# Modulated transformer block: eight linear-attention layers, then top-two mixture of experts

A Trainium2 kernel in raw Bass, and a series of changes to it. Each change is traced through the code, then its result is given.

The tokens are split into four chunks of 512, and eight layers of elementwise linear attention and feed-forward give 32 items that pass through a software pipeline of slots; a slot handles item `s` at its first stage and items `s - 1`, `s - 2` and `s - 3` at later ones. Each engine runs its own program: the tensor engine does matmuls and transposes into eight PSUM banks, the scalar engine evaluates Exp, Ln, Gelu and affine steps, the vector engine does statistics, products and routing, and Pool does residual adds and powers. Slots 3 to 30 run in a loop, the others are unrolled, and two drain slots `NI` and `NI + 1` overlap the start of the second half. That half normalizes and modulates the result, scores eight experts, keeps two per token, and runs two shared and eight routed units, with weights and activations of the gate and up products split into high and low parts from the third unit of the first chunk on. Every hand-over between engines, and every reuse of a bank or buffer by another engine, is ordered by a counting semaphore.

## The inputs

The reference program's inputs, by name, type and shape:

~~~text
L0_attn_x: float32 [8, 256, 128]
L0_attn_Wq: float32 [8, 128, 128]
L0_attn_bq: float32 [8, 128]
L0_attn_Wk: float32 [8, 128, 128]
L0_attn_bk: float32 [8, 128]
L0_attn_Wv: float32 [8, 128, 128]
L0_attn_bv: float32 [8, 128]
L0_attn_Wo: float32 [8, 128, 128]
L0_attn_bo: float32 [8, 128]
L0_attn_ln1_s: float32 [8, 128]
L0_attn_ln1_b: float32 [8, 128]
L0_attn_Wf1: float32 [8, 128, 512]
L0_attn_bf1: float32 [8, 512]
L0_attn_Wf2: float32 [8, 512, 128]
L0_attn_bf2: float32 [8, 128]
L0_attn_ln2_s: float32 [8, 128]
L0_attn_ln2_b: float32 [8, 128]
L0_ffn_router_w: float32 [128, 8]
L0_ffn_gate_w: float32 [8, 128, 128]
L0_ffn_up_w: float32 [8, 128, 128]
L0_ffn_down_w: float32 [8, 128, 128]
L0_ffn_shared_gate_w: float32 [128, 256]
L0_ffn_shared_up_w: float32 [128, 256]
L0_ffn_shared_down_w: float32 [256, 128]
L0_c: float32 [8, 128]
L0_wmod: float32 [128, 768]
~~~

## The kernel

This version passes the check below. Parts that the changes do not touch are left out, as marked.

~~~python
import math
from contextlib import ExitStack
import concourse.bass as bass
from concourse import mybir
ALU = mybir.AluOpType
ACT = mybir.ActivationFunctionType
F32 = mybir.dt.float32
F32R = mybir.dt.float32r
BF16 = mybir.dt.bfloat16
AX_X = mybir.AxisListType.X
P = 128
NB, L, D = 8, 256, 128
LAYERS, F = 8, 512
E = 8
G = 512
CH = NB * L // G
HB = G // L
T = G // P
FJ = F // P
NI = LAYERS * CH
SHARED = 2
U = SHARED + E
FIRST = 2
EPS_LN, EPS_Z, EPS_MOD = 1e-6, 1e-6, 1e-5
LN_SET = "natural_log_exp_and_others"
def adaln_block(nc, x, w_qkv, w_o, w_f1, w_f2, v_a, v_bo, v_ln1, v_bf1, v_bf2, v_ln2, c_t, w_mod,
                w_router, w_unit, ident_in, select_in, lower_in, out):
    with ExitStack() as ctx:
        def sb(name, shape, dt=F32):
            return ctx.enter_context(nc.sbuf_tensor(name, shape, dt))
        def sem(name):
            return ctx.enter_context(nc.semaphore(name))
# ... lines 33 to 88 left out
        su = [sb(f"su{i}", [P, G]) for i in range(2)]
        sc = [sb(f"sc{i}", [P, G]) for i in range(3)]
        sc_hi = [sb(f"sc_hi{i}", [P, G], F32R) for i in range(2)]
        sc_lo = [sb(f"sc_lo{i}", [P, G], F32R) for i in range(2)]
        yf = sb("yf", [P, G])
        ot = [sb(f"ot{i}", [P, T, D]) for i in range(2)]
        bank = [ctx.enter_context(nc.psum_tensor(f"bank{i}", [P, G], F32)) for i in range(8)]
        ps_k, ps_q, ps_v, ps_f0, ps_f1, ps_b, ps_d, ps_y = bank
        ps_ff = [ps_f0, ps_f1, ps_y, ps_k]
        gate_bank, up_bank = [ps_k, ps_f1], [ps_b, ps_f0]
        def gates(i):
            return gate_bank[i % 2] if i else ps_v
        ld = {k: sem(f"ld_{k}") for k in ("const", "mod", "moe", "wqkv", "va", "wo", "vbo", "vln1",
                                          "wf1", "vbf1", "wf2", "vbf2", "vln2")}
        ld["x0"] = [sem(f"ld_x0_{c}") for c in range(CH)]
        consts_set, padded = sem("consts_set"), sem("padded")
        silu_c, mod_mm, mod_copied, mod_done = sem("silu_c"), sem("mod_mm"), sem("mod_copied"), sem("mod_done")
        ga_parts = sem("ga_parts")
        k_mm, q_mm, v_mm = sem("k_mm"), sem("q_mm"), sem("v_mm")
        ek_ready, eq_ready = sem("ek_ready"), sem("eq_ready")
        bk1_ready, elu_q, kpos_ready = sem("bk1_ready"), sem("elu_q"), sem("kpos_ready")
        mk_ready, k_ready, mq_ready, q_ready = sem("mk_ready"), sem("k_ready"), sem("mq_ready"), sem("q_ready")
        rk_ready, kv_ready, nck_ready = sem("rk_ready"), sem("kv_ready"), sem("nck_ready")
        lden_ready, dd_ready, v_ready = sem("lden_ready"), sem("dd_ready"), sem("v_ready")
        wo_mm, g1_ready, y1_ready = sem("wo_mm"), sem("g1_ready"), sem("y1_ready")
        ff1_mm, h_ready, ff2_mm, g2_ready, y2_ready = (sem("ff1_mm"), sem("h_ready"), sem("ff2_mm"),
                                                       sem("g2_ready"), sem("y2_ready"))
        x2_ready, x_ready = sem("x2_ready"), sem("x_ready")
        to_tm = {k: sem(f"to_tm{k}") for k in "BDF"}
        bn_done = {k: sem(f"bn_done{k}") for k in "IBDF"}
# ... lines 119 to 122 left out
        to_fm = {k: sem(f"to_fm{k}") for k in "IBDF"}
        zf_ready, x_new, hf_ready = sem("zf_ready"), sem("x_new"), sem("hf_ready")
        moe_consts, score_mm = sem("moe_consts"), sem("score_mm")
        lg_ready, ex_ready = sem("lg_ready"), sem("ex_ready")
        rt = sem("rt")
# ... lines 128 to 137 left out
        def buf(k, n):
            return f"F{n % 2}" if k == "F" else f"I{n}" if k == "I" else k
        def rows_of(k, n):
            return hf[n][:].rearrange("p (t d) -> p t d", t=T) if k == "I" else xh[k][:]
        def half(ap, h):
            return ap[:, h * L:(h + 1) * L]
        def has(n):
            return not isinstance(n, int) or 0 <= n < NI
        def wait(eng, s, value):
            if not isinstance(value, int) or value > 0:
                eng.wait_ge(s, value)
        def routed(i):
            return i // U * E + max(i % U - SHARED, 0)
        def run(extra, place):
            if extra and place in extra:
                extra[place]()
        def splits(i):
            return min(max(i - FIRST, 0), CH * U - FIRST - 2)
        def unit_done(eng, i):
            if i % U >= SHARED:
                eng.wait_ge(sc_ready, routed(i) + 1)
            else:
                eng.wait_ge(su_ready, i + 1)
        def slots(eng, one_slot, extra=None):
            one_slot(0, 0, 0, extra)
            for s in range(1, CH - 1):
                one_slot(s, s % CH, s // CH)
            with eng.Fori(0, LAYERS - 1) as i:
                for j in range(CH):
                    s = CH - 1 + j
                    one_slot(i * CH + s, s % CH, i + s // CH)
            one_slot(NI - 1, CH - 1, LAYERS - 1)
        block = ctx.enter_context(nc.Block())
        @block.sync
        def _(sp):
            for c in range(CH):
                x0_rows = x0[:, c, :, :].rearrange("p (h j) d -> p h j d", h=HB)
                sp.dma_start(x0_rows, x_rows[:, c]).then_inc(ld["x0"][c], 16)
                if c == 0:
                    sp.dma_start(ident[:], ident_in).then_inc(ld["const"], 16)
            def layer_loads(l, first):
                if not first:
                    sp.wait_ge(v_mm, CH * l)
                    sp.dma_start(wqkv[:], w_qkv[l]).then_inc(ld["wqkv"], 16)
                    sp.wait_ge(kv_ready, CH * l)
                    sp.wait_ge(elu_q, CH * l)
                    sp.wait_ge(bk1_ready, l)
                    sp.dma_start(va[:], v_a[l]).then_inc(ld["va"], 16)
                if not first:
                    sp.wait_ge(wo_mm, CH * l)
                sp.dma_start(wo[:], w_o[l]).then_inc(ld["wo"], 16)
                if not first:
                    sp.wait_ge(g1_ready, CH * l)
                sp.dma_start(vbo[:], v_bo[l]).then_inc(ld["vbo"], 16)
                if not first:
                    sp.wait_ge(x2_ready, HB * CH * l)
                sp.dma_start(vln1[:], v_ln1[l]).then_inc(ld["vln1"], 16)
                if not first:
                    sp.wait_ge(ff1_mm, FJ * CH * l)
# ... lines 197 to 209 left out
            layer_loads(0, True)
            sp.dma_start(wr[:], w_router).then_inc(ld["moe"], 16)
            sp.dma_start(sel32[:], select_in).then_inc(ld["moe"], 16)
            sp.dma_start(lower[:], lower_in).then_inc(ld["moe"], 16)
            for u in range(U):
                sp.dma_start(wu[:, u], w_unit[:, u]).then_inc(ld["moe"], 16)
            with sp.Fori(1, LAYERS) as l:
                layer_loads(l, False)
# ... lines 218 to 223 left out
        MOE_LOADS = 16 * (3 + U)
        ORDER = list(range(FIRST, U)) + list(range(FIRST))
        @block.tensor
        def _(pe):
            def transposes(out_bank, src, done):
                for j in range(T):
                    t = src[:, j, :] if len(src.shape) == 3 else src[:, j * P:(j + 1) * P]
                    mm = nc.tensor.transpose(out_bank[:, j * P:(j + 1) * P], t, ident[:])
                mm.then_inc(done, 1)
            pe.wait_ge(ld["const"], 16)
            pe.wait_ge(ld["mod"], 32)
            pe.wait_ge(silu_c, 1)
            for m in range(6):
                mm = nc.tensor.matmul(ps_y[:, m * NB:(m + 1) * NB], wmod[:, m * D:(m + 1) * D], sct[:],
                                      start=True, stop=True)
            mm.then_inc(mod_mm, 1)
            def keep_awake(n, out_bank):
                for _ in range(n):
                    nc.tensor.transpose(out_bank[:, 0:P], ident[:], ident[:])
            def first_to_fm(c):
                pe.wait_ge(normed["I"], c + 1)
                transposes([ps_f0, ps_f1, ps_b, ps_d][c], rows_of("I", c), to_fm["I"])
            def rest_to_fm():
                for c in range(1, CH):
                    first_to_fm(c)
            first_to_fm(0)
            def slot(s, c, l, extra=None):
                a, b, f, d = s, s - 1, s - 2, s - 3
                if has(a):
                    pe.wait_ge(x_ready, a + 1)
                    if c == 0:
                        pe.wait_ge(ld["wqkv"], 4 * a + 16)
                    if has(a - 3):
                        pe.wait_ge(h_ready, 4 * (a - 3) + 4)
                    elif has(a - 1):
                        pe.wait_ge(k_ready, a)
                    nc.tensor.matmul(ps_k[:], wqkv[:, 0:P], xs[c][:], start=True, stop=True).then_inc(k_mm, 1)
                    if has(a - 1):
                        pe.wait_ge(elu_q, a)
                    nc.tensor.matmul(ps_q[:], wqkv[:, P:2 * P], xs[c][:], start=True, stop=True).then_inc(q_mm, 1)
                    if has(a - 1):
                        pe.wait_ge(kv_ready, a)
                    nc.tensor.matmul(half(ps_v, 0), wqkv[:, 2 * P:3 * P], half(xs[c], 0), start=True, stop=True)
                if has(f):
# ... lines 268 to 273 left out
                def last_norm_to_tm():
                    pe.wait_ge(y2_ready, d + 1)
                    pe.wait_ge(x_ready, d + CH)
                    transposes(ps_d, y2, to_tm["D"])
                if has(d) and has(b):
                    last_norm_to_tm()
                def ff1(j):
                    if j == 0:
                        wait(pe, g2_ready, f)
                        if isinstance(f, int) and f == 0:
                            pe.wait_ge(mod_copied, 1)
                        if (c - 2) % CH == 0:
                            pe.wait_ge(ld["wf1"], 4 * f + 16)
                    if j == 3:
                        pe.wait_ge(k_ready, a + 1 if has(a) else NI)
                        if not has(a):
                            pe.wait_ge(h_ready, 4 * f)
                    if j == 0:
                        for h in range(HB):
                            pe.wait_ge(x2_ready, HB * f + h + 1)
                            mm = nc.tensor.matmul(half(ps_ff[0], h), wf1[:, 0:P], half(x2[(c - 2) % CH], h),
                                                  start=True, stop=True)
                    else:
                        mm = nc.tensor.matmul(ps_ff[j][:], wf1[:, j * P:(j + 1) * P], x2[(c - 2) % CH][:],
                                              start=True, stop=True)
                    mm.then_inc(ff1_mm, 1)
                def ff2(j):
                    if j == 0 and (c - 2) % CH == 0:
                        pe.wait_ge(ld["wf2"], 4 * f + 16)
                    pe.wait_ge(h_ready, 4 * f + j + 1)
                    mm = nc.tensor.matmul(ps_f0[:], wf2[:, j, :], hid[:, j, :], start=(j == 0), stop=(j == FJ - 1))
                    if j == FJ - 1:
                        mm.then_inc(ff2_mm, 1)
                if has(f):
                    ff1(0)
                    ff1(1)
                    ff1(2)
                    if not has(a):
                        ff1(3)
                if has(b):
                    pe.wait_ge(v_ready, b + 1)
                    if (c - 1) % CH == 0:
                        pe.wait_ge(ld["wo"], 4 * b + 16)
                    wait(pe, x2_ready, HB * b)
                    if isinstance(b, int) and b == 0:
                        pe.wait_ge(x_ready, CH)
                    nc.tensor.matmul(ps_b[:], wo[:], vt[(c - 1) % CH][:], start=True, stop=True).then_inc(wo_mm, 1)
                if has(d) and not has(b):
                    last_norm_to_tm()
                run(extra, "before ff2")
                if has(f):
                    ff2(0)
                    if has(a):
                        ff1(3)
                run(extra, "middle")
                if has(f):
                    ff2(1)
                if has(b):
                    pe.wait_ge(y1_ready, b + 1)
                    transposes(ps_b, y1, to_tm["B"])
                if has(d):
                    pe.wait_ge(normed["D"], d + 1)
                    transposes(ps_d, xh["D"], to_fm["D"])
                if has(f):
                    ff2(2)
                    ff2(3)
            slots(pe, slot, {"middle": rest_to_fm})
            last = NI - 1
            def zf_to_tm(c):
                pe.wait_ge(zf_ready, c + 1)
                if c == 0:
                    pe.wait_ge(elu_q, NI)
                if c:
                    pe.wait_ge(lg_ready, c)
                if c > 2:
                    pe.wait_ge(ot_ready, c - 2)
                transposes(ps_q, zf, to_tm["F"])
            def norm_to_fm(c):
                pe.wait_ge(normed["F"], c + 1)
                if c == 0:
                    pe.wait_ge(kv_ready, NI)
                if c:
                    pe.wait_ge(cst_ready, c)
                if c == 2:
                    pe.wait_ge(x_ready, NI + CH)
                transposes(ps_v, xh["F"], to_fm["F"])
            def scores(c):
                pe.wait_ge(hf_ready, c + 1)
                pe.wait_ge(x_new, c + 1)
                if c > 1:
                    pe.wait_ge(ot_ready, c - 1)
                for j in range(T):
                    mm = nc.tensor.matmul(ps_q[:, j * E:(j + 1) * E], hf[c][:, j * P:(j + 1) * P], wr[:],
                                          start=True, stop=True)
                mm.then_inc(score_mm, 1)
            def weights_to_fm(c):
                pe.wait_ge(moe_consts, 1)
                pe.wait_ge(cs_ready, c + 1)
                pe.wait_ge(hf_ready, c + 1)
# ... lines 373 to 378 left out
            def last_to_tm():
                pe.wait_ge(y2_ready, NI)
                pe.wait_ge(hf_ready, 2)
                pe.wait_ge(cst_ready, 2)
                transposes(ps_v, y2, to_tm["D"])
            def last_to_fm():
                pe.wait_ge(normed["D"], NI)
                transposes(ps_v, xh["D"], to_fm["D"])
            def product(bank, i, m):
                c, u = divmod(i, U)
                if i < FIRST:
                    return nc.tensor.matmul(bank[:], wu[:, u, m, :], hf[0][:], start=True, stop=True)
                nc.tensor.matmul(bank[:], wu_hi[:, u, m, :], h_hi[c % 2][:], start=True, stop=False)
                nc.tensor.matmul(bank[:], wu_lo[:, u, m, :], h_hi[c % 2][:], start=False, stop=False)
                return nc.tensor.matmul(bank[:], wu_hi[:, u, m, :], h_lo[c % 2][:], start=False, stop=True)
            def gate(i):
                c, u = divmod(i, U)
                if i == 0:
                    pe.wait_ge(hf_ready, 1)
                if c == 0 and i >= FIRST:
                    pe.wait_ge(wu_hi_ready, i - FIRST + 1)
                    pe.wait_ge(wu_lo_ready, i - FIRST + 1)
                if c == 1 and u < FIRST:
                    pe.wait_ge(wu_hi_ready, U - FIRST + u + 1)
                    pe.wait_ge(wu_lo_ready, U - FIRST + u + 1)
                if i == FIRST or (c and u == 0):
                    pe.wait_ge(h_hi_ready, c + 1)
                    pe.wait_ge(h_lo_ready, c + 1)
                if i in (1, 2):
                    pe.wait_ge(h_ready, FJ * NI)
                if i >= 2:
                    pe.wait_ge(sg_ready, i - 1)
                product(gates(i), i, 0).then_inc(gate_mm, 1)
            def up(i):
                c, u = divmod(i, U)
                if i == 0:
                    pe.wait_ge(x2_ready, HB * NI)
                if i == 1:
                    pe.wait_ge(g2_ready, NI)
                if i >= 2:
                    pe.wait_ge(su_ready, i - 1)
                product(up_bank[i % 2], i, 1).then_inc(up_mm, 1)
# ... lines 421 to 437 left out
            def broadcast(i):
# ... lines 439 to 445 left out
                e = u - SHARED
                nc.tensor.matmul(ps_d[:], sel[:, e * P:(e + 1) * P], cst[c % 2][:],
                                 start=True, stop=True).then_inc(bc_mm, 1)
            def result_to_tm(c):
                pe.wait_ge(yf_ready, HB * (c + 1))
                pe.wait_ge(lg_ready, min(c + 2, CH))
                pe.wait_ge(x_new, min(c + 3, CH))
                if c:
                    pe.wait_ge(ot_ready, c)
                transposes(ps_q, yf, out_tm)
            def scores_0():
                pe.wait_ge(ld["moe"], MOE_LOADS)
                scores(0)
            def unit_0():
                gate(0)
                up(0)
            slot(NI, 0, LAYERS, {"start": lambda: zf_to_tm(0)})
            pe.wait_ge(kv_ready, NI)
            keep_awake(10, ps_v)
            norm_to_fm(0)
            pe.wait_ge(x_new, 1)
            keep_awake(9, ps_q)
            slot(NI + 1, 1, LAYERS, {"start": scores_0, "before ff2": unit_0})
            for i in range(CH * U):
                c, u = divmod(i, U)
                n = c + 1
                if u == 3 and n < CH:
                    zf_to_tm(n)
                if i == U + 2:
                    last_to_tm()
                if i:
                    gate(i)
                    up(i)
                    if u == 1:
# ... lines 480 to 496 left out
        def _(act):
            act.dma_start(ct[:], c_t).then_inc(ld["mod"], 16)
            act.dma_start(wmod[:], w_mod).then_inc(ld["mod"], 16)
            act.dma_start(wqkv[:], w_qkv[0]).then_inc(ld["wqkv"], 16)
            act.dma_start(va[:], v_a[0]).then_inc(ld["va"], 16)
            act.wait_ge(ld["mod"], 32)
            nc.scalar.activation(sct[:], ct[:], ACT.Silu).then_inc(silu_c, 1)
            act.wait_ge(mod_done, 1)
            def first_norm(c):
                act.wait_ge(to_fm["I"], c + 1)
                for h in range(HB):
                    b = c * HB + h
                    ev = nc.scalar.activation(half(xs[c], h), half([ps_f0, ps_f1, ps_b, ps_d][c], h), ACT.Identity,
                                              bias=mod[:, 0, b:b + 1], scale=m1[:, 0, b:b + 1])
                ev.then_inc(x_ready, 1)
            def rest_of_first_norm():
                for c in range(1, CH):
                    first_norm(c)
            first_norm(0)
            act.wait_ge(consts_set, 4)
            def slot(s, c, l, extra=None):
                a, b, f, d = s, s - 1, s - 2, s - 3
                if has(d):
                    act.wait_ge(ff2_mm, d + 1)
                    if (c - 3) % CH == 0:
                        act.wait_ge(ld["vbf2"], 4 * d + 16)
                    nc.scalar.activation(g2[:], ps_f0[:], ACT.Gelu_apprx_tanh, bias=vbf2[:, 0:1]).then_inc(g2_ready, 1)
                run(extra, "start")
                if (has(a) or has(b)) and not (isinstance(s, int) and s == 1):
                    nc.scalar.preload_act_table_set(LN_SET)
                if has(b):
                    act.wait_ge(q_ready, b + 1)
                    nc.scalar.activation(lden[:], qk[:], ACT.Ln, bias=c_eps[:, 0:1]).then_inc(lden_ready, 1)
                    act.wait_ge(lden_ready, b + 1)
                    nc.scalar.activation(dd[:], lden[:], ACT.Exp, bias=c_lneps[:, 0:1], scale=-1.0).then_inc(dd_ready, 1)
                if has(a):
                    act.wait_ge(k_mm, a + 1)
                    if c == 0:
                        act.wait_ge(ld["va"], 4 * a + 16)
                    nc.scalar.activation(ek[:], ps_k[:], ACT.Exp, bias=va[:, 0:1]).then_inc(ek_ready, 1)
                    act.wait_ge(q_mm, a + 1)
                    nc.scalar.activation(eq[:], ps_q[:], ACT.Exp, bias=va[:, 1:2]).then_inc(eq_ready, 1)
                for j in range(FJ):
                    if has(f):
                        act.wait_ge(ff1_mm, 4 * f + j + 1)
                        if j == 0 and (c - 2) % CH == 0:
                            act.wait_ge(ld["vbf1"], 4 * f + 16)
                        nc.scalar.activation(hid[:, j, :], ps_ff[j][:], ACT.Gelu_apprx_tanh,
                                             bias=vbf1[:, j:j + 1]).then_inc(h_ready, 1)
                    if j == 0:
                        run(extra, "after the first gelu")
                    if j == 0 and has(b):
                        act.wait_ge(wo_mm, b + 1)
                        if (c - 1) % CH == 0:
                            act.wait_ge(ld["vbo"], 4 * b + 16)
                        nc.scalar.activation(g1[:], ps_b[:], ACT.Gelu_apprx_tanh, bias=vbo[:, 0:1]).then_inc(g1_ready, 1)
                    if j == 1:
                        run(extra, "middle")
                    if j == 3:
                        run(extra, "before the last norm")
                    if j == 3 and has(d):
                        act.wait_ge(to_fm["D"], d + 1)
                        if (c - 3) % CH == 0:
                            act.wait_ge(ld["vln2"], 4 * d + 16)
                        nc.scalar.activation(xs[(c - 3) % CH][:], ps_d[:], ACT.Identity,
                                             bias=vln2[:, 1:2], scale=vln2[:, 0:1]).then_inc(x_ready, 1)
                run(extra, "end")
            slots(act, slot, {"middle": rest_of_first_norm})
            act.wait_ge(ld["moe"], MOE_LOADS)
            def second_norm(c):
                act.wait_ge(to_fm["F"], c + 1)
                for h in range(HB):
                    b = c * HB + h
                    ev = nc.scalar.activation(half(hf[c], h), half(ps_v, h), ACT.Identity,
                                              bias=mod[:, 3, b:b + 1], scale=m1[:, 1, b:b + 1])
                ev.then_inc(hf_ready, 1)
            def scaled(c):
                act.wait_ge(x_ready, NI + c + 1)
                if c:
                    act.wait_ge(to_tm["F"], c)
                for h in range(HB):
                    b = c * HB + h
                    z = nc.scalar.activation(half(zf, h), half(xs[c], h), ACT.Copy, scale=gt[:, 0, b:b + 1])
                z.then_inc(zf_ready, 1)
            def mixture_sum(c):
                act.wait_ge(down_mm, (c + 1) * U)
                if c:
                    act.wait_ge(out_tm, c)
                for h in range(HB):
                    b = c * HB + h
                    nc.scalar.activation(half(yf, h), half(ps_y, h), ACT.Copy,
                                         scale=gt[:, 1, b:b + 1]).then_inc(yf_ready, 1)
            def exponentials(c):
                act.wait_ge(lg_ready, c + 1)
                nc.scalar.activation(ex[:], lg[:], ACT.Exp).then_inc(ex_ready, 1)
            def weights(c):
                act.wait_ge(cst_mm, c + 1)
                if c >= 2:
                    act.wait_ge(bc_mm, (c - 1) * E)
                nc.scalar.activation(cst[c % 2][0:2 * E, :], ps_v[0:2 * E, :], ACT.Copy).then_inc(cst_ready, 1)
            def split_h_hi(n):
                act.wait_ge(hf_ready, n + 1)
                if n >= 2:
                    act.wait_ge(up_mm, (n - 1) * U)
                    act.wait_ge(h_lo_ready, n - 1)
                nc.scalar.activation(h_hi[n % 2][:], hf[n][:], ACT.Copy).then_inc(h_hi_ready, 1)
            def split_weights_hi(us):
                for u in us:
                    nc.scalar.activation(wu_hi[:, u, :, :], wu[:, u, :, :], ACT.Copy).then_inc(wu_hi_ready, 1)
            def first_scores():
                second_norm(0)
                split_h_hi(0)
                exponentials(0)
            scaled(0)
            slot(NI, 0, LAYERS, {"after the first gelu": lambda: split_weights_hi(ORDER[:3]),
                                "before the last norm": lambda: split_weights_hi(ORDER[3:5]),
                                "end": lambda: split_weights_hi(ORDER[5:7])})
            slot(NI + 1, 1, LAYERS, {"start": first_scores, "before the last norm": lambda: split_weights_hi(ORDER[7:])})
            act.wait_ge(ff2_mm, NI)
            nc.scalar.activation(g2[:], ps_f0[:], ACT.Gelu_apprx_tanh, bias=vbf2[:, 0:1]).then_inc(g2_ready, 1)
            for i in range(CH * U):
                c, u = divmod(i, U)
                n = c + 1
                act.wait_ge(gate_mm, i + 1)
                if i >= 2:
                    act.wait_ge(su_ready, i - 1)
                nc.scalar.activation(sg[i % 2][:], gates(i)[:], ACT.Silu).then_inc(sg_ready, 1)
                if splits(i) > splits(i - 1):
                    k = splits(i - 1)
                    unit_done(act, i - 1)
# ... lines 627 to 630 left out
                if i == U + 4:
                    act.wait_ge(to_fm["D"], NI)
                    nc.scalar.activation(xs[CH - 1][:], ps_v[:], ACT.Identity,
                                         bias=vln2[:, 1:2], scale=vln2[:, 0:1]).then_inc(x_ready, 1)
                if u == 6 and n < CH:
                    second_norm(n)
                    split_h_hi(n)
                if u == 1 and c:
# ... lines 639 to 647 left out
        def _(pool):
            nc.gpsimd.memset(sel[:].bitcast(F32), 0.0).then_inc(padded, 1)
            for i in range(2):
                nc.gpsimd.memset(cst[i][:].bitcast(F32), 0.0).then_inc(padded, 1)
            nc.gpsimd.memset(c_half[:], -0.5).then_inc(consts_set, 1)
            nc.gpsimd.memset(c_eps[:], EPS_Z).then_inc(consts_set, 1)
# ... lines 654 to 656 left out
            def rstd(k, n):
                pool.wait_ge(var_ready[k], n + 1)
                nc.gpsimd.tensor_tensor(rs[buf(k, n)][:], ve[buf(k, n)][:], c_half[:], ALU.pow).then_inc(rstd_ready[k], 1)
            for c in range(CH):
                rstd("I", c)
            def slot(s, c, l, extra=None):
                a, b, d = s, s - 1, s - 3
                if has(d):
                    pool.wait_ge(g2_ready, d + 1)
                    nc.gpsimd.tensor_tensor(y2[:], g2[:], x2[(c - 3) % CH][:], ALU.add).then_inc(y2_ready, 1)
                    rstd("D", d)
                if has(b):
                    pool.wait_ge(g1_ready, b + 1)
                    nc.gpsimd.tensor_tensor(y1[:], g1[:], xs[(c - 1) % CH][:], ALU.add).then_inc(y1_ready, 1)
                if has(a):
                    pool.wait_ge(elu_q, a + 1)
                    pool.wait_ge(k_ready, a + 1)
                    nc.gpsimd.tensor_tensor(kpos[:], ksum[:], c_tiny[:], ALU.add).then_inc(kpos_ready, 1)
                    for h in range(HB):
                        qh = nc.gpsimd.tensor_scalar(half(qk, h), half(elu_q_sb, h), 1.0, ksum[:, h:h + 1],
                                                     ALU.add, ALU.mult)
                    qh.then_inc(q_ready, 1)
                run(extra, "end")
                if has(b):
                    rstd("B", b)
            def split_weights_lo(us):
                for u in us:
                    pool.wait_ge(wu_hi_ready, ORDER.index(u) + 1)
                    nc.gpsimd.tensor_tensor(wu_lo[:, u, :, :], wu[:, u, :, :], wu_hi[:, u, :, :].bitcast(F32),
                                            ALU.subtract).then_inc(wu_lo_ready, 1)
# ... lines 687 to 693 left out
            def split_h(c):
                if c >= 2:
                    pool.wait_ge(up_mm, (c - 1) * U)
                pool.wait_ge(h_hi_ready, c + 1)
                nc.gpsimd.tensor_tensor(h_lo[c % 2][:], hf[c][:], h_hi[c % 2][:].bitcast(F32),
                                        ALU.subtract).then_inc(h_lo_ready, 1)
# ... lines 700 to 720 left out
        def _(dve):
# ... lines 722 to 739 left out
            def normalize(k, n, src):
                q = buf(k, n)
                dve.wait_ge(agg_done[k], 3 * n + 3)
                dve.wait_ge(rstd_ready[k], n + 1)
                for j in range(T):
                    ap = nc.vector.tensor_scalar(rows_of(k, n)[:, j, :], src[:, j, :], mean[q][:, j:j + 1], rs[q][:, j:j + 1],
                                                 ALU.subtract, ALU.mult)
                ap.then_inc(normed[k], 1)
            def tiles(ps):
                return ps[:].rearrange("p (t d) -> p t d", t=T)
            def modulation():
                dve.wait_ge(mod_mm, 1)
                nc.vector.tensor_copy(mod[:].rearrange("p m b -> p (m b)"), ps_y[:, 0:6 * NB]).then_inc(mod_copied, 1)
                dve.wait_ge(mod_copied, 1)
                for i, (cc, gg) in enumerate(((1, 2), (4, 5))):
                    nc.vector.tensor_scalar(m1[:, i, :], mod[:, cc, :], 1.0, None, ALU.add).then_inc(ga_parts, 1)
                    nc.vector.tensor_scalar(gsg[:, i, :], mod[:, gg, :], 0.0, 2.0, ALU.is_ge, ALU.mult).then_inc(ga_parts, 1)
                    nc.vector.scalar_tensor_tensor(out=gab[:, i, :], in0=mod[:, gg, :], scalar=-1.0, in1=mod[:, gg, :],
                                                   op0=ALU.mult, op1=ALU.max).then_inc(ga_parts, 1)
                dve.wait_ge(ga_parts, 6)
                nc.vector.tensor_scalar(gab[:], gab[:], 0.25, None, ALU.max).then_inc(ga_parts, 1)
                dve.wait_ge(ga_parts, 7)
                nc.vector.scalar_tensor_tensor(out=gt[:], in0=gsg[:], scalar=-1.0, in1=gab[:],
                                               op0=ALU.add, op1=ALU.mult).then_inc(mod_done, 1)
# ... lines 764 to 771 left out
            def slot(s, c, l, extra=None):
                a, b, f, d = s, s - 1, s - 2, s - 3
                if has(f):
                    dve.wait_ge(to_fm["B"], f + 1)
                    if (c - 2) % CH == 0:
                        dve.wait_ge(ld["vln1"], 4 * f + 16)
                    for h in range(HB):
                        nc.vector.tensor_scalar(half(x2[(c - 2) % CH], h), half(ps_b, h), vln1[:, 0:1], vln1[:, 1:2],
                                                ALU.mult, ALU.add).then_inc(x2_ready, 1)
                if has(b):
# ... lines 782 to 786 left out
                    vv.then_inc(v_ready, 1)
                run(extra, "before the last norm")
                if has(d):
                    dve.wait_ge(to_tm["D"], d + 1)
                    stats("D", d, tiles(ps_d), EPS_LN)
                if has(a):
                    if c == 0:
                        dve.wait_ge(ld["va"], 16 * l + 16)
                        nc.vector.tensor_scalar(bk1[:], va[:, 0:1], 1.0, None, ALU.add).then_inc(bk1_ready, 1)
                    dve.wait_ge(ek_ready, a + 1)
                    nc.vector.tensor_scalar(mk[:], ek[:], 1.0, None, ALU.min).then_inc(mk_ready, 1)
                    if c == 0:
                        dve.wait_ge(bk1_ready, l + 1)
                    dve.wait_ge(eq_ready, a + 1)
                    nc.vector.tensor_scalar(mq[:], eq[:], 1.0, -1.0, ALU.min, ALU.add).then_inc(mq_ready, 1)
                    dve.wait_ge(mk_ready, a + 1)
                    for h in range(HB):
                        kh = nc.vector.scalar_tensor_tensor(out=half(kk, h), in0=half(ps_k, h), scalar=bk1[:, 0:1],
                                                            in1=half(mk, h), op0=ALU.add, op1=ALU.max,
                                                            accum_out=ksum[:, h:h + 1])
                    kh.then_inc(k_ready, 1)
                run(extra, "within the last norm")
                if has(d):
                    normalize("D", d, tiles(ps_d))
                run(extra, "after the last norm")
                if has(a):
                    dve.wait_ge(mq_ready, a + 1)
                    nc.vector.scalar_tensor_tensor(out=elu_q_sb[:], in0=ps_q[:], scalar=va[:, 1:2], in1=mq[:],
                                                   op0=ALU.add, op1=ALU.max).then_inc(elu_q, 1)
                if has(b):
                    dve.wait_ge(to_tm["B"], b + 1)
                    stats("B", b, tiles(ps_b), EPS_LN)
                if has(a):
                    dve.wait_ge(k_ready, a + 1)
                    dve.wait_ge(v_mm, a + 1)
                    for h in range(HB):
                        kv = nc.vector.scalar_tensor_tensor(out=half(kv_full, h), in0=half(ps_v, h), scalar=va[:, 2:3],
                                                            in1=half(kk, h), op0=ALU.add, op1=ALU.mult,
                                                            accum_out=kvsum[:, h:h + 1])
                    kv.then_inc(kv_ready, 1)
                    dve.wait_ge(kpos_ready, a + 1)
                    nc.vector.reciprocal(rk[:], kpos[:]).then_inc(rk_ready, 1)
                run(extra, "within the first norm")
                if has(b):
                    normalize("B", b, tiles(ps_b))
                if has(a):
                    dve.wait_ge(kv_ready, a + 1)
                    dve.wait_ge(rk_ready, a + 1)
                    nc.vector.scalar_tensor_tensor(out=nck[:], in0=kvsum[:], scalar=-1.0, in1=rk[:],
                                                   op0=ALU.mult, op1=ALU.mult).then_inc(nck_ready, 1)
            slots(dve, slot)
            STEPS = 9
            def step(n, op):
                op.then_inc(rt, 1)
                dve.wait_ge(rt, n)
            def residual(c):
                dve.wait_ge(to_tm["F"], c + 1)
                nc.vector.tensor_tensor(x0[:, c], tiles(ps_q), x0[:, c], ALU.add).then_inc(x_new, 1)
            def residual_stats(c):
                dve.wait_ge(x_new, c + 1)
                stats("F", c, x0[:, c], EPS_MOD)
            def second_norm(c):
                if c:
                    dve.wait_ge(to_fm["F"], c)
                normalize("F", c, x0[:, c])
# ... lines 852 to 854 left out
            def v4(t):
                return t[:].rearrange("p t (a b) -> p t a b", a=E)
            def route_scores(c):
                n = STEPS * c
                dve.wait_ge(score_mm, c + 1)
                score = ps_q[:, 0:T * E].rearrange("p (t e) -> p t e", t=T)
                step(n + 1, nc.vector.tensor_reduce(mx[:], score, AX_X, ALU.max))
                nc.vector.tensor_tensor(lg[:], score, mx[:].unsqueeze(2).to_broadcast([P, T, E]),
                                        ALU.subtract).then_inc(lg_ready, 1)
                dve.wait_ge(lg_ready, c + 1)
                nc.vector.tensor_tensor(v4(cmp_gt), other, own, ALU.is_gt)
                step(n + 2, nc.vector.tensor_tensor(v4(cmp_eq), other, own, ALU.is_equal))
            def route_compare(c):
                n = STEPS * c
                step(n + 3, nc.vector.tensor_tensor(v4(cmp_lo), v4(cmp_eq), low, ALU.mult))
                step(n + 4, nc.vector.tensor_tensor(cmp_all[:], cmp_gt[:], cmp_lo[:], ALU.add))
            def route_ranks(c):
                n = STEPS * c
                step(n + 5, nc.vector.tensor_reduce(rank[:], v4(cmp_all), AX_X, ALU.add))
                dve.wait_ge(ex_ready, c + 1)
                step(n + 6, nc.vector.tensor_reduce(sm[:], ex[:], AX_X, ALU.add))
                nc.vector.reciprocal(rsm[:], sm[:])
                step(n + 7, nc.vector.scalar_tensor_tensor(out=comb[:], in0=rank[:], scalar=1.5, in1=ex[:],
                                                           op0=ALU.is_lt, op1=ALU.mult))
            def route_weights(c):
                n = STEPS * c
                step(n + 8, nc.vector.tensor_tensor(comb2[:], comb[:], rsm[:].unsqueeze(2).to_broadcast([P, T, E]),
                                                    ALU.mult))
                if c:
                    dve.wait_ge(cst_mm, c)
                step(n + 9, nc.vector.tensor_copy(cs[:, :, 0, :].bitcast(F32R), comb2[:]))
                nc.vector.tensor_tensor(cs[:, :, 1, :].bitcast(F32R), comb2[:], cs[:, :, 0, :],
                                        ALU.subtract).then_inc(cs_ready, 1)
            def result(c):
                dve.wait_ge(out_tm, c + 1)
                if c >= 2:
                    dve.wait_ge(stored[c % 2], 16 * (c // 2))
                nc.vector.tensor_tensor(ot[c % 2][:], tiles(ps_q), x0[:, c], ALU.add).then_inc(ot_ready, 1)
            def select_rounded():
                dve.wait_ge(ld["moe"], MOE_LOADS)
                dve.wait_ge(padded, 1)
                nc.vector.tensor_copy(sel[0:2 * E, :], sel32[0:2 * E, :]).then_inc(moe_consts, 1)
            def residual_0():
                residual(0)
                residual_stats(0)
            slot(NI, 0, LAYERS, {"within the last norm": select_rounded, "after the last norm": residual_0, "within the first norm": lambda: second_norm(0)})
            slot(NI + 1, 1, LAYERS, {"before the last norm": lambda: route_scores(0)})
            route_compare(0)
            route_ranks(0)
            route_weights(0)
            for i in range(CH * U):
                c, u = divmod(i, U)
                n = c + 1
                if n < CH:
                    if u == 3:
                        residual(n)
                    if u == 4:
                        residual_stats(n)
                    if u == 5:
                        second_norm(n)
                    if u == 8:
                        route_compare(n)
# ... lines 917 to 920 left out
                if i == U + 2:
                    dve.wait_ge(to_tm["D"], NI)
                    stats("D", NI - 1, tiles(ps_v), EPS_LN)
                if i == U + 3:
                    normalize("D", NI - 1, tiles(ps_v))
# ... lines 926 to 943 left out
def kernel(**inputs):
# ... lines 945 to 947 left out
    def w(name):
        return np.asarray(inputs[name])
    def stack(*names):
        return np.ascontiguousarray(np.stack([w(n) for n in names], axis=-1))
# ... lines 952 to 983 left out
    args = [nc.dram_tensor(k, a.shape, mybir.dt.from_np(a.dtype), kind="ExternalInput").ap() for k, a in arrays.items()]
    result = nc.dram_tensor("out_0", (NB * L, D), F32, kind="ExternalOutput").ap()
# ... lines 986 to 989 left out
~~~

## The check

Each version is built for the chip and then run in the instruction-level simulator with its race detector on. The run must end, and the outputs must be finite and agree with the reference within bounds. A version can fail by a data race (a PSUM bank conflict among them), a semaphore race, a deadlock, NaN or inf, wrong values, a read of memory that it has not written, or a refusal by the build. The simulator fills memory that was never written with NaN and refuses most reads of bytes that still belong to an earlier tile.

## Change 1, to the kernel above

~~~diff
--- before.py
+++ after.py
@@ -460,11 +460,7 @@
                 gate(0)
                 up(0)
             slot(NI, 0, LAYERS, {"start": lambda: zf_to_tm(0)})
-            pe.wait_ge(kv_ready, NI)
-            keep_awake(10, ps_v)
             norm_to_fm(0)
-            pe.wait_ge(x_new, 1)
-            keep_awake(9, ps_q)
             slot(NI + 1, 1, LAYERS, {"start": scores_0, "before ff2": unit_0})
             for i in range(CH * U):
                 c, u = divmod(i, U)
~~~

The change removes from the tensor engine's stream two `keep_awake` calls and the waits on `kv_ready` and `x_new` in front of them. Two things are to be checked: whether `norm_to_fm(0)` writes `ps_v` only after the vector engine's last `kv_ready` read of it, and whether `scores(0)` writes `ps_q` only after `residual(0)` has read it.

`norm_to_fm(0)` waits `pe.wait_ge(normed["F"], c + 1)` and, under `if c == 0:`, `pe.wait_ge(kv_ready, NI)`, and only then runs `transposes(ps_v, xh["F"], to_fm["F"])`. `kv.then_inc(kv_ready, 1)` sits on the second half of each item, so 32 means that item 31's `half(ps_v, 1)` has been read. The Trainium skill's PSUM page calls the VectorE queue strict FIFO, so the first half's read stands ahead of it. The deleted wait for `kv_ready` is therefore repeated inside the function that writes the bank.

`residual(0)` reads `tiles(ps_q)` and raises `x_new` from that same instruction. `scores(0)` waits for `hf_ready` at 1 and `pe.wait_ge(x_new, c + 1)`, also 1, before its first matmul into `ps_q`, so the read is complete before the write.

The deleted transposes carry no `then_inc`, so no count moves. They filled only columns 0 to 127 of `ps_v` and `ps_q`. `norm_to_fm(0)` writes all 512 columns of `ps_v`, and `scores(0)` writes the 32 columns of `ps_q` that `route_scores(0)` reads.

Verdict: it passes the check.

Result: the version passed the check.

## Change 2, to the kernel above

~~~diff
--- before.py
+++ after.py
@@ -890,15 +890,16 @@
                 if c >= 2:
                     dve.wait_ge(stored[c % 2], 16 * (c // 2))
                 nc.vector.tensor_tensor(ot[c % 2][:], tiles(ps_q), x0[:, c], ALU.add).then_inc(ot_ready, 1)
-            def select_rounded():
+            def consts_and_scores_0():
                 dve.wait_ge(ld["moe"], MOE_LOADS)
-                dve.wait_ge(padded, 1)
-                nc.vector.tensor_copy(sel[0:2 * E, :], sel32[0:2 * E, :]).then_inc(moe_consts, 1)
+                route_scores(0)
             def residual_0():
                 residual(0)
                 residual_stats(0)
-            slot(NI, 0, LAYERS, {"within the last norm": select_rounded, "after the last norm": residual_0, "within the first norm": lambda: second_norm(0)})
-            slot(NI + 1, 1, LAYERS, {"before the last norm": lambda: route_scores(0)})
+            slot(NI, 0, LAYERS, {"after the last norm": residual_0, "within the first norm": lambda: second_norm(0)})
+            slot(NI + 1, 1, LAYERS, {"before the last norm": consts_and_scores_0})
+            dve.wait_ge(padded, 1)
+            nc.vector.tensor_copy(sel[0:2 * E, :], sel32[0:2 * E, :]).then_inc(moe_consts, 1)
             route_compare(0)
             route_ranks(0)
             route_weights(0)
~~~

The change moves the rounding of `sel32` into `sel` from slot `NI` to after slot `NI + 1`, and the `MOE_LOADS` wait to just before `route_scores(0)`. Two things are to be checked: whether no wait on `moe_consts` blocks work that the vector engine needs before signalling it, and whether the vector engine's reads of `sel32` and `lower` all follow the `MOE_LOADS` wait.

`weights_to_fm(c)` waits `pe.wait_ge(moe_consts, 1)` and on the next line `pe.wait_ge(cs_ready, c + 1)`. The first `cs_ready` comes from the last instruction of `route_weights(0)`, which stands after the moved `tensor_copy` in the vector engine's program. The Trainium skill's PSUM page calls that queue strict FIFO. So the tensor engine is held at this point until a later vector instruction than the copy, and the wait on `moe_consts` holds back nothing that `cs_ready` does not. The copy's own `dve.wait_ge(padded, 1)` is met by Pool's first instruction, the memset of `sel`, which has no wait in front of it.

`MOE_LOADS` is 16 * (3 + 10) = 208: `wr`, `sel32`, `lower` and ten slices of `wu`, 16 each, so 208 is reached only when all thirteen have landed. `consts_and_scores_0` waits for it in slot `NI + 1`, ahead of `route_scores(0)`. The copy from `sel32` and `route_compare(0)`, which multiplies by `low`, come after that slot. The extras left in slot `NI`, `residual_0` and `second_norm(0)`, work on `ps_q` and `x0`. Every read follows the wait.

Verdict: it passes the check.

Result: the version passed the check.

## Change 3, to the kernel above

~~~diff
--- before.py
+++ after.py
@@ -323,8 +323,7 @@
                 run(extra, "before ff2")
                 if has(f):
                     ff2(0)
-                    if has(a):
-                        ff1(3)
+                    ff1(3)
                 run(extra, "middle")
                 if has(f):
                     ff2(1)
~~~

The change drops the `has(a)` condition from the `ff1(3)` call that follows `ff2(0)` in the tensor engine's slot. Two things are to be checked: whether `ff1_mm` rises by exactly `FJ` per item in every slot, so that the scalar engine's waits match their matmuls, and whether no matmul writes `ps_k` while the scalar engine's fourth Gelu into `hid` may be reading it.

In slots 2 to 31 `has(a)` is true, so `ff1(3)` runs once, after `ff2(0)`, and `ff1_mm` reaches 30 * 4 = 120. In slot `NI`, `a` is 32 and `f` is 30: `if not has(a):` issues `ff1(3)` after `ff1(2)`, giving 124, and the unconditional call issues it again, giving 125. That is five for one item. In slot `NI + 1` the scalar engine's first Gelu into `hid` waits for 4 * 31 + 1 = 125, a count already spent. This second fault lies a slot later than the one below.

`ps_ff[3]` is `ps_k`. In slot `NI` the fourth Gelu waits for `ff1_mm` at 124, which the first `ff1(3)` supplies, and then reads `ps_k`. The second `ff1(3)` writes `ps_k` after waits for `k_ready` at 32 and `h_ready` at 120; `ff2(0)` before it needed only 121. The fourth Gelu raises `h_ready` to 124, which the second matmul does not await, and the Gelu does not await 125.

So write and read of one bank are unordered. Rewriting equal values does not help: the Trainium skill's PSUM page says colliding reads return wrong data.

Verdict: it fails with a data race.

Result: the version failed with a data race.

~~~text
PsumBankConflict: PSUM bank conflict (core 0): Activation READ(bank0) and the earlier PE WRITE(bank0) both use PSUM bank 0, partitions 0-31, and nothing orders them: the earlier instruction is PE instruction #947 and engine Activation is only synchronized with PE instructions through #945. Two engines may not access one 2048-byte PSUM bank within the same 32-partition quadrant at the same time, reads included and whether or not their bytes overlap (here partitions 0-127 on PE and 0-127 on Activation): the bank is one single-ported RAM per partition and the hardware does not arbitrate. On trn2 the NEFF runs to completion and NRT reports TRAINIUM_NC_ERROR_TYPE_PSUM_COLLISION (NRT_EXEC_COMPLETED_WITH_ERR, code 1004), a colliding read can return corrupted data and a colliding Activation or DVE write is mostly dropped; measured for every pairing of a PE write, an Activation read or write and a DVE read or write in one block, clean across quadrants and across banks. Order the two with a semaphore wait, or put them on different banks. (neuron-cc's scheduler fences such pairs, in a pass concourse does not run; Tile serializes the accesses to each PSUM bank.)
[cut]
~~~
